# A change to a kernel

A Trainium2 kernel in Tile for eight cores. Each change is traced through the code before it is run; then its result is given, and at the end why.

## The inputs

From the reference program:

~~~python
kernel_name = 'mk_decoder_postln_d1_seqx_r8_86984d'
~~~

The reference program's inputs, by name, type and shape, before any split over the cores:

~~~text
x: bfloat16 [32, 56, 128]
ctx_768: bfloat16 [32, 1500, 96]
L0_attn_Wq: bfloat16 [16, 8, 128]
L0_attn_Wk: bfloat16 [4, 8, 128]
L0_attn_Wv: bfloat16 [4, 8, 128]
L0_attn_Wp: bfloat16 [128, 128]
L0_attn_bp: bfloat16 [128]
L0_xattn_Wq: bfloat16 [128, 512]
L0_xattn_Wk: bfloat16 [96, 512]
L0_xattn_Wv: bfloat16 [96, 512]
L0_xattn_Wo: bfloat16 [512, 128]
L0_xattn_bo: bfloat16 [128]
L0_ffn_gate_w: bfloat16 [128, 8]
L0_ffn_w_gate: bfloat16 [8, 128, 256]
L0_ffn_w_up: bfloat16 [8, 128, 256]
L0_ffn_w_down: bfloat16 [8, 256, 128]
L0_ffn_ws_gate: bfloat16 [128, 256]
L0_ffn_ws_up: bfloat16 [128, 256]
L0_ffn_ws_down: bfloat16 [256, 128]
~~~

## The kernel

This version passes the check below. Lines that stand in the diff are not repeated here, as marked.

~~~python
from concourse import mybir
from concourse.masks import make_identity
# ... lines 3 to 8 stand in the diff
NB, T, C = 4, 56, 128
NK, KP, KT, D = 1500, 125, 12, 96
HX = 8
QW = HX * T
EPS = 1e-5
def input_shard_spec():
    m = ("core_a", "core_b", "hbm")
    return {"x": (m, None, None), "ctx_768": (m, None, None)}
def kernel(tc, ins, outs):
# ... lines 18 to 24 stand in the diff
        pU = es.enter_context(tc.psum_pool(name="pU", bufs=2))
# ... lines 26 to 35 stand in the diff
        wp_n = cst.tile([128, C], BF, name="wp_n")
        xwq = cst.tile([128, 512], BF, name="xwq")
        xwk = cst.tile([D, 512], BF, name="xwk")
        xwv = cst.tile([D, 512], BF, name="xwv")
        xwo = cst.tile([128, 4, C], BF, name="xwo")
        bcol = cst.tile([128, 2], BF, name="bcol")
        ctxn = cst.tile([KP, NB, KT, D + 1], BF, name="ctxn")
        wg = cst.tile([128, 9, 256], BF, name="wg")
# ... lines 44 to 81 stand in the diff
        nc.sync.dma_start(out=wg[:, 0:8, :], in_=ins["L0_ffn_w_gate"][:, :, :].rearrange("e h d -> h e d"))
        nc.sync.dma_start(out=wg[:, 8, :], in_=ins["L0_ffn_ws_gate"][:, :])
        nc.sync.dma_start(out=wu[:, 0:8, :], in_=ins["L0_ffn_w_up"][:, :, :].rearrange("e h d -> h e d"))
# ... lines 85 to 375 stand in the diff
            cc.remote_dma_broadcast_einops(evB[:], resB[:].rearrange("p i c -> p (i c)"), remote_sem=sb, repeat="R p f -> S p R f")
            cc.wait_inc(sa, 16, acquire=[evA[:]])
            cc.wait_inc(sb, 16, acquire=[evB[:]])
        nc.sync.dma_start(out=of[0:112], in_=evA[:, :, 0:C])
        nc.scalar.dma_start(out=of[112:168], in_=evA[0:T, :, C : 2 * C])
        nc.sync.dma_start(out=of[168:224], in_=evB[:])
~~~

## The check

Each version is built for the chip and then run in the instruction-level simulator with its race detector on. The run must end, and the outputs must be finite and agree with the reference within bounds. A version can fail by a data race, a semaphore race, a deadlock, NaN or inf, wrong values, a read of memory that it has not written, or a refusal by the build. The simulator fills memory that was never written with NaN and refuses most reads of bytes that still belong to an earlier tile. Tile gives a tile its slot at its first write; tiles of one tag take their slots in the order in which the code first writes them, while other ready work may be reordered; a deadlock over slots is found when the kernel is built.

## Change 1, to the kernel above

~~~diff
--- before.py
+++ after.py
@@ -3,6 +3,7 @@
 BF = mybir.dt.bfloat16
 HF = mybir.dt.float16
 F32 = mybir.dt.float32
+PF = mybir.dt.float32
 ACT = mybir.ActivationFunctionType
 ALU = mybir.AluOpType
 AX = mybir.AxisListType
@@ -18,7 +19,9 @@
     nc = tc.nc
     x_in, ctx_in, out = ins["x"], ins["ctx_768"], outs[0]
     from contextlib import ExitStack
-    with ExitStack() as es:
+    ET = mybir.EngineType
+    ENGS = {ET.PE, ET.Activation, ET.DVE, ET.Pool, ET.SP}
+    with ExitStack() as es, ExitStack() as es2:
         cst = es.enter_context(tc.sbuf_pool(name="cst", bufs=1))
         wk = es.enter_context(tc.sbuf_pool(name="wk", bufs=2))
         pS = es.enter_context(tc.psum_pool(name="pS", bufs=2))
@@ -26,10 +29,11 @@
         pM = es.enter_context(tc.psum_pool(name="pM", bufs=2))
         def misc(dt=F32):
             return pM.tile([128, 512 if dt == F32 else 1024], dt, name="misc", tag="misc")
-        def ubank(dt=F32):
-            return pU.tile([128, 512 if dt == F32 else 1024], dt, name="U", tag="U")
+        def ubank(dt=F32, name="U"):
+            return pU.tile([128, 512 if dt == F32 else 1024], dt, name=name, tag="U")
         def big():
             return pS.tile([128, 2, 512], F32, name="big", tag="big")
+        es2.enter_context(tc.manual_schedule(engines=ENGS))
         xT = cst.tile([128, NB * T], BF, name="xT")
         wq_n = cst.tile([128, C], BF, name="wq_n")
         wkv_n = cst.tile([64, C], BF, name="wkv_n")
@@ -44,38 +48,55 @@
         wu = cst.tile([128, 9, 256], BF, name="wu")
         wd = cst.tile([128, 9, 2, C], BF, name="wd")
         gw = cst.tile([128, 8], BF, name="gw")
-        def load_ctx(b, eng):
-            eng.dma_start(out=ctxn[:, b, :, 0:D], in_=ctx_in[b].rearrange("(p t) d -> p t d", t=KT))
+        evA = cst.tile([112, 8, 2 * C], BF, name="evA")
+        evB = cst.tile([T, 8, C], BF, name="evB")
+        resA = cst.tile([112, 2, C], BF, name="resA")
+        resB = cst.tile([T, 1, C], BF, name="resB")
+        ones = cst.tile([128, 256], BF, name="ones")
+        warm = cst.tile([128, 8], F32, name="warm")
+        ident = cst.tile([128, 128], BF, name="ident")
+        caus = cst.tile([128, T], BF, name="caus")
+        id16 = cst.tile([128, 128], HF, name="id16")
+        Cm = cst.tile([128, 128], BF, name="Cm")
+        avg = cst.tile([128, 1], BF, name="avg")
+        wqT = cst.tile([128, 4, 4, 32], BF, name="wqT")
+        wkT = cst.tile([128, 4, 32], BF, name="wkT")
+        wvT = cst.tile([128, 32], BF, name="wvT")
+        kT = cst.tile([128, 2, 2, 64], HF, name="kT")
+        vr = cst.tile([128, 2, 4, 9], PF, name="vr")
+        mhalf = cst.tile([128, 1], F32, name="mhalf")
+        econ = cst.tile([128, 8], F32, name="econ")
         nc.scalar.dma_start(out=wq_n[:], in_=ins["L0_attn_Wq"][:, :, :].rearrange("h d c -> (h d) c"))
         nc.scalar.dma_start(out=wkv_n[0:32, :], in_=ins["L0_attn_Wk"][:, :, :].rearrange("h d c -> (h d) c"))
         nc.scalar.dma_start(out=wkv_n[32:64, :], in_=ins["L0_attn_Wv"][:, :, :].rearrange("h d c -> (h d) c"))
         nc.sync.dma_start_transpose(xT[:], x_in[:, :, :].rearrange("b q c -> (b q) c"))
-        warm = cst.tile([128, 8], F32, name="warm")
         nc.vector.memset(warm[:], 0.0)
-        nc.scalar.activation(warm[:, 0:4], warm[:, 4:8], ACT.Exp)
-        ident = cst.tile([128, 128], BF, name="ident")
-        make_identity(nc, ident[:])
-        ones = cst.tile([128, 512], BF, name="ones")
+        nc.vector.memset(ident[:], 0.0)
+        nc.vector.memset(caus[:], 0.0)
         nc.vector.memset(ones[:], 1.0)
         nc.vector.memset(ctxn[:, :, :, D : D + 1], 1.0)
-        load_ctx(0, nc.sync)
-        nc.sync.dma_start(out=xwq[:], in_=ins["L0_xattn_Wq"][:, :])
-        nc.sync.dma_start(out=xwk[:], in_=ins["L0_xattn_Wk"][:, :])
-        nc.sync.dma_start(out=wp_n[:], in_=ins["L0_attn_Wp"][:, :])
-        caus = cst.tile([128, T], BF, name="caus")
-        nc.vector.memset(caus[:], 0.0)
+        nc.scalar.activation(warm[:, 0:4], warm[:, 4:8], ACT.Exp)
+        nc.gpsimd.affine_select(out=ident[:], in_=ident[:], pattern=[[-1, 128]], compare_op=ALU.not_equal,
+                                fill=1.0, base=0, channel_multiplier=1)
         for b in range(2):
             nc.gpsimd.affine_select(
                 out=caus[64 * b : 64 * b + 64, :], in_=caus[64 * b : 64 * b + 64, :], pattern=[[1, T]],
                 compare_op=ALU.is_ge, fill=-1e30, base=0, channel_multiplier=-1)
-        nc.gpsimd.dma_start(out=bcol[:, 0:1], in_=ins["L0_attn_bp"][:].unsqueeze(1))
-        nc.gpsimd.dma_start(out=bcol[:, 1:2], in_=ins["L0_xattn_bo"][:].unsqueeze(1))
-        nc.gpsimd.dma_start(out=xwv[:], in_=ins["L0_xattn_Wv"][:, :])
-        nc.gpsimd.dma_start(out=xwo[:], in_=ins["L0_xattn_Wo"][:, :].rearrange("(j p) c -> p j c", p=128))
-        mhalf = cst.tile([128, 1], F32, name="mhalf")
         nc.gpsimd.memset(mhalf[:], -0.5)
-        econ = cst.tile([128, 8], F32, name="econ")
         nc.gpsimd.memset(econ[:], 2.718281828459045)
+        nc.gpsimd.memset(resA[:, 1, :], 0.0)
+        nc.gpsimd.memset(evA[0:1, 0, 0:2], 0.0)
+        nc.gpsimd.memset(evB[0:1, 0, 0:2], 0.0)
+        def load_ctx(b, eng):
+            eng.dma_start(out=ctxn[:, b, :, 0:D], in_=ctx_in[b].rearrange("(p t) d -> p t d", t=KT))
+        nc.sync.dma_start(out=wp_n[:], in_=ins["L0_attn_Wp"][:, :])
+        load_ctx(0, nc.sync)
+        nc.sync.dma_start(out=xwq[:], in_=ins["L0_xattn_Wq"][:, :])
+        nc.sync.dma_start(out=xwk[:], in_=ins["L0_xattn_Wk"][:, :])
+        nc.sync.dma_start(out=bcol[:, 0:1], in_=ins["L0_attn_bp"][:].unsqueeze(1))
+        nc.sync.dma_start(out=bcol[:, 1:2], in_=ins["L0_xattn_bo"][:].unsqueeze(1))
+        nc.sync.dma_start(out=xwo[:], in_=ins["L0_xattn_Wo"][:, :].rearrange("(j p) c -> p j c", p=128))
+        nc.sync.dma_start(out=xwv[:], in_=ins["L0_xattn_Wv"][:, :])
         for b in range(1, NB):
             load_ctx(b, nc.sync)
         nc.sync.dma_start(out=gw[:], in_=ins["L0_ffn_gate_w"][:, :])
@@ -85,291 +106,449 @@
         nc.sync.dma_start(out=wu[:, 8, :], in_=ins["L0_ffn_ws_up"][:, :])
         nc.sync.dma_start(out=wd[:, 0:8, :, :], in_=ins["L0_ffn_w_down"][:, :, :].rearrange("e (k p) h -> p e k h", p=128))
         nc.sync.dma_start(out=wd[:, 8, :, :], in_=ins["L0_ffn_ws_down"][:, :].rearrange("(k p) h -> p k h", p=128))
-        id16 = cst.tile([128, 128], HF, name="id16")
-        nc.vector.tensor_copy(id16[:], ident[:])
-        Cm = cst.tile([128, 128], BF, name="Cm")
-        nc.vector.tensor_scalar_add(Cm[:], ident[:], -1.0 / 128)
-        avg = cst.tile([128, 1], BF, name="avg")
+        nc.vector.memset(wqT[:], 0.0)
+        nc.vector.memset(wkT[:], 0.0)
+        nc.vector.memset(kT[:], 0.0)
+        nc.vector.memset(vr[:, :, :, 8:9], 1.0)
         nc.vector.memset(avg[:], 1.0 / 128)
-        wqT = cst.tile([128, 4, 4, 32], BF, name="wqT")
-        nc.vector.memset(wqT[:], 0.0)
-        wkT = cst.tile([128, 4, 32], BF, name="wkT")
-        nc.vector.memset(wkT[:], 0.0)
-        wvT = cst.tile([128, 32], BF, name="wvT")
-        kT = cst.tile([128, 2, 2, 64], HF, name="kT")
-        nc.vector.memset(kT[:], 0.0)
-        vr = cst.tile([128, 2, 4, 9], HF, name="vr")
-        nc.vector.memset(vr[:, :, :, 8:9], 1.0)
-        sel8 = cst.tile([8, 8, 128], BF, name="sel8")
-        pt = misc(BF)
-        nc.tensor.transpose(pt[:, 0:128], wq_n[:], ident[:])
-        nc.tensor.transpose(pt[:, 128:192], wkv_n[:], ident[0:64, 0:64])
-        nc.vector.tensor_copy(wqT[:, :, :, 0:8], pt[:, 0:128].rearrange("p (g h d) -> p h g d", g=4, h=4))
-        nc.scalar.copy(wkT[:, :, 0:8], pt[:, 128:160].rearrange("p (g d) -> p g d", g=4))
-        nc.scalar.copy(wvT[:], pt[:, 160:192])
-        def rstd(var, n):
-            ve = wk.tile([128, 1], F32, name="ve")
-            rs = wk.tile([128, 1], F32, name="rs")
-            nc.vector.tensor_scalar_add(ve[:n, :], var, EPS)
-            nc.gpsimd.tensor_tensor(rs[:n, :], ve[:n, :], mhalf[:n, :], op=ALU.pow)
-            return rs[:n, :]
-        def ln_t(po, n, bias, dst):
+        x1T = cst.tile([128, NB * T], HF, name="x1T")
+        qpT = cst.tile([D, NB, QW], HF, name="qpT")
+        M = cst.tile([128, HX, D], HF, name="M")
+        VO = cst.tile([D, HX, C], HF, name="VO")
+        WpC = cst.tile([64, 2, C], HF, name="WpC")
+        bias = cst.tile([128, 2], F32, name="bias")
+        ctxT = cst.tile([D, NB, KT, KP], BF, name="ctxT")
+        wt = cst.tile([128, 4, 3, 128], BF, name="wt")
+        x2T = cst.tile([128, NB, T], HF, name="x2T")
+        xw = cst.tile([128, 8, NB, T], HF, name="xw")
+        vcopy, acopy = nc.vector.tensor_copy, nc.scalar.copy
+        def dummies(n, w=256):
+            d = ubank()
+            for _ in range(n):
+                nc.tensor.matmul(d[:, 0:w], lhsT=ones[:, 0:128], rhs=ones[:, 0:w], start=True, stop=True)
+        def ln_t(po, n, bias, dst, fast):
             sq = wk.tile([128, 112], BF, name="sq")
-            nc.scalar.activation(sq[:, :n], po, ACT.Square, bias=bias)
             zb = wk.tile([128, 112], F32, name="zb")
-            nc.vector.tensor_scalar(zb[:, :n], po, bias, None, op0=ALU.add)
+            if fast:
+                nc.scalar.activation(sq[:, :n], po, ACT.Square, bias=bias)
+                nc.vector.tensor_scalar(zb[:, :n], po, bias, None, op0=ALU.add)
+            else:
+                nc.vector.tensor_scalar(zb[:, :n], po, bias, None, op0=ALU.add)
+                nc.vector.tensor_tensor(sq[:, :n], zb[:, :n], zb[:, :n], op=ALU.mult)
+            yield
             pv = misc()
             nc.tensor.matmul(pv[0:n, 0:1], lhsT=sq[:, :n], rhs=avg[:], start=True, stop=True)
             ve = wk.tile([128, 1], F32, name="ve")
             rs = wk.tile([128, 1], HF, name="rs16")
             nc.vector.tensor_scalar_add(ve[:n, :], pv[0:n, 0:1], EPS)
             nc.gpsimd.tensor_tensor(rs[:n, :], ve[:n, :], mhalf[:n, :], op=ALU.pow)
+            yield
+            yield
             pb = misc()
             nc.tensor.matmul(pb[:, 0:n], lhsT=rs[:n, :].to_broadcast([n, 128]), rhs=id16[0:n, 0:n], start=True, stop=True)
             nc.vector.tensor_tensor(dst, zb[:, :n], pb[:, 0:n], op=ALU.mult)
+            yield
         def layernorm(ps, dst, n):
             st = wk.tile([128, 6], F32, name="st")
             ag = wk.tile([128, 2], F32, name="ag")
+            ve = wk.tile([128, 1], F32, name="ve")
+            rs = wk.tile([128, 1], F32, name="rs")
             nc.vector.bn_stats(st[:n, :], ps)
             nc.vector.bn_aggr(ag[:n, :], st[:n, :])
-            rs = rstd(ag[:n, 1:2], n)
-            nc.vector.tensor_scalar(dst, ps, ag[:n, 0:1], rs, op0=ALU.subtract, op1=ALU.mult)
-        x1T = cst.tile([128, NB * T], HF, name="x1T")
-        qpT = cst.tile([D, NB, QW], HF, name="qpT")
-        M = cst.tile([128, HX, D], HF, name="M")
-        VO = cst.tile([D, HX, C], HF, name="VO")
-        WpC = cst.tile([64, 2, C], HF, name="WpC")
-        bias = cst.tile([128, 2], F32, name="bias")
-        def selfattn_scores(i):
+            nc.vector.tensor_scalar_add(ve[:n, :], ag[:n, 1:2], EPS)
+            nc.gpsimd.tensor_tensor(rs[:n, :], ve[:n, :], mhalf[:n, :], op=ALU.pow)
+            nc.vector.tensor_scalar(dst, ps, ag[:n, 0:1], rs[:n, :], op0=ALU.subtract, op1=ALU.mult)
+        def masks(S):
+            for g2 in range(2):
+                for b in range(2):
+                    nc.tensor.matmul(S[64 * b : 64 * b + 64, g2, 0:224], lhsT=ident[:, 64 * b : 64 * b + 64], rhs=caus[:].unsqueeze(1).to_broadcast([128, 4, T]), start=True, stop=False)
+        def qkv(i, alloc):
             xTi = xT[:, 112 * i : 112 * i + 112]
-            pq = misc()
+            pq = alloc()
             for h in range(4):
                 nc.tensor.matmul(pq[:, 112 * h : 112 * h + 112], lhsT=wqT[:, h, :, :].rearrange("p g d -> p (g d)"), rhs=xTi, start=True, stop=True)
-            pk = misc()
+            pk = alloc()
             nc.tensor.matmul(pk[:, 0:112], lhsT=wkT[:].rearrange("p g d -> p (g d)"), rhs=xTi, start=True, stop=True)
             for b in range(2):
                 nc.tensor.matmul(pk[64 * b : 64 * b + T, 128:160], lhsT=xT[:, 112 * i + T * b : 112 * i + T * b + T], rhs=wvT[:], start=True, stop=True)
+            return pq, pk
+        def qkv_copy(i, pq, pk, second):
             qT = wk.tile([128, 4, 112], HF, name="qT")
-            nc.vector.tensor_copy(qT[:, 0:2, :].rearrange("p h n -> p (h n)"), pq[:, 0:224])
-            nc.scalar.copy(qT[:, 2:4, :].rearrange("p h n -> p (h n)"), pq[:, 224:448])
-            nc.vector.tensor_copy(kT[:, i, :, 0:T], pk[:, 0:112].rearrange("p (b q) -> p b q", b=2))
+            vcopy(qT[:, 0:2, :].rearrange("p h n -> p (h n)"), pq[:, 0:224])
+            second(qT[:, 2:4, :].rearrange("p h n -> p (h n)"), pq[:, 224:448])
+            vcopy(kT[:, i, :, 0:T], pk[:, 0:112].rearrange("p (b q) -> p b q", b=2))
             for b in range(2):
                 r = slice(64 * b, 64 * b + T)
-                nc.vector.tensor_copy(vr[r, i, :, 0:8], pk[r, 128:160].rearrange("p (g d) -> p g d", g=4))
-            P = wk.tile([128, 4, 224], BF, name="P")
-            for gp in range(2):
-                S = big()
-                for g2 in range(2):
-                    for b in range(2):
-                        nc.tensor.matmul(S[64 * b : 64 * b + 64, g2, 0:224], lhsT=ident[:, 64 * b : 64 * b + 64], rhs=caus[:].unsqueeze(1).to_broadcast([128, 4, T]), start=True, stop=False)
-                for g2 in range(2):
-                    g = 2 * gp + g2
-                    r = slice(32 * g, 32 * g + 32)
-                    for b in range(2):
-                        nc.tensor.matmul(S[64 * b : 64 * b + 64, g2, 0:224], lhsT=kT[r, i, b, :], rhs=qT[r, :, T * b : T * b + T], start=False, stop=True, tile_position=(32 * g, 64 * b))
-                nc.scalar.activation(P[:, 2 * gp : 2 * gp + 2, :], S[:, :, 0:224], ACT.Exp, scale=8 ** -0.5)
-            return P
-        def selfattn_out(i, P):
-            nd = big()
-            for j in range(8):
+                second(vr[r, i, :, 0:8], pk[r, 128:160].rearrange("p (g d) -> p g d", g=4))
+            return qT
+        def qk(i, gp, S, qT):
+            for g2 in range(2):
+                g = 2 * gp + g2
+                r = slice(32 * g, 32 * g + 32)
+                for b in range(2):
+                    nc.tensor.matmul(S[64 * b : 64 * b + 64, g2, 0:224], lhsT=kT[r, i, b, :], rhs=qT[r, :, T * b : T * b + T], start=False, stop=True, tile_position=(32 * g, 64 * b))
+        def sexp(P, gp, S):
+            nc.scalar.activation(P[:, 2 * gp : 2 * gp + 2, :], S[:, :, 0:224], ACT.Exp, scale=8 ** -0.5)
+        def pv(i, P, nd, js):
+            for j in js:
                 for b in range(2):
                     r = slice(64 * b, 64 * b + T)
                     nc.tensor.matmul(nd[0:112, b, 9 * j : 9 * j + 9], lhsT=P[r, j // 2, 112 * (j % 2) : 112 * (j % 2) + 112], rhs=vr[r, i, j // 2, :], start=True, stop=True)
+        def selfout(i, nd, fast):
             ndv = nd[0:112, :, 0:72].rearrange("p b (j d) -> p b j d", d=9)
             rd = wk.tile([112, 2, 8], F32, name="rd")
             Z = wk.tile([112, 2, 8, 8], HF, name="Z")
             nc.vector.reciprocal(rd[:], ndv[:, :, :, 8])
             nc.vector.tensor_tensor(Z[:], ndv[:, :, :, 0:8], rd[:].unsqueeze(3).to_broadcast([112, 2, 8, 8]), op=ALU.mult)
+            yield
             pz = misc(HF)
             for b in range(2):
                 nc.tensor.transpose(pz[0:64, 112 * b : 112 * b + 112], Z[:, b, :, :].rearrange("p j d -> p (j d)"), id16[0:112, 0:112])
             ZT = wk.tile([64, 2, 2, T], HF, name="ZT")
-            nc.vector.tensor_copy(ZT[:].rearrange("p h b q -> p b h q"), pz[0:64, 0:224].rearrange("p (b h q) -> p b h q", b=2, h=2))
+            vcopy(ZT[:].rearrange("p h b q -> p b h q"), pz[0:64, 0:224].rearrange("p (b h q) -> p b h q", b=2, h=2))
+            yield
             po = misc()
             nc.tensor.matmul(po[:, 0:112], lhsT=Cm[:], rhs=xT[:, 112 * i : 112 * i + 112], start=True, stop=False)
             for h2 in range(2):
                 nc.tensor.matmul(po[:, 0:112], lhsT=WpC[:, h2, :], rhs=ZT[:, h2, :, :].rearrange("p b q -> p (b q)"), start=False, stop=(h2 == 1))
-            ln_t(po[:, 0:112], 112, bias[:, 0:1], x1T[:, 112 * i : 112 * i + 112])
+            yield from ln_t(po[:, 0:112], 112, bias[:, 0:1], x1T[:, 112 * i : 112 * i + 112], fast)
+        wp_r = cst.tile([128, 2, 8, 8], BF, name="wp_r")
         def wp_weights():
-            p = misc()
-            wp_r = cst.tile([128, 2, 8, 8], BF, name="wp_r")
-            nc.vector.tensor_copy(wp_r[:], wp_n[:].rearrange("c (j t d) -> c t j d", t=2, d=8))
+            p = ubank()
+            vcopy(wp_r[:], wp_n[:].rearrange("c (j t d) -> c t j d", t=2, d=8))
             for h2 in range(2):
                 nc.tensor.matmul(p[0:64, C * h2 : C * h2 + C], lhsT=wp_r[:, h2, :, :].rearrange("p j d -> p (j d)"), rhs=Cm[:], start=True, stop=True)
             nc.tensor.matmul(p[:, 256:258], lhsT=Cm[:], rhs=bcol[:], start=True, stop=True)
-            nc.vector.tensor_copy(WpC[:].rearrange("p a c -> p (a c)"), p[0:64, 0:256])
-            nc.vector.tensor_copy(bias[:], p[:, 256:258])
-        def qproj(i):
-            qp = big()
+            return p
+        def wp_copy(p):
+            vcopy(WpC[:].rearrange("p a c -> p (a c)"), p[0:64, 0:256])
+            vcopy(bias[:], p[:, 256:258])
+        def qproj_mm(i, qp):
             for h in range(HX):
                 nc.tensor.matmul(qp[0:D, h // 4, 112 * (h % 4) : 112 * (h % 4) + 112], lhsT=M[:, h, :], rhs=x1T[:, 112 * i : 112 * i + 112], start=True, stop=True)
-            for b in range(2):
-                for j in range(2):
-                    src = qp[0:D, j, 0:448].rearrange("p (h b q) -> p h b q", h=4, b=2)[:, :, b, :]
-                    dst = qpT[:, 2 * i + b, 224 * j : 224 * j + 224].rearrange("p (h q) -> p h q", h=4)
-                    (nc.scalar.copy if j else nc.vector.tensor_copy)(dst, src)
-        ctxT = cst.tile([D, NB, KT, KP], BF, name="ctxT")
-        def ctx_transpose(b):
+        def qproj_copy(i, b, j, qp, eng):
+            src = qp[0:D, j, 0:448].rearrange("p (h b q) -> p h b q", h=4, b=2)[:, :, b, :]
+            dst = qpT[:, 2 * i + b, 224 * j : 224 * j + 224].rearrange("p (h q) -> p h q", h=4)
+            eng(dst, src)
+        def qproj1():
+            for j in range(2):
+                p = misc()
+                for h in range(4):
+                    nc.tensor.matmul(p[0:D, 112 * h : 112 * h + 112], lhsT=M[:, 4 * j + h, :], rhs=x1T[:, 112:224], start=True, stop=True)
+                for b in range(2):
+                    src = p[0:D, 0:448].rearrange("p (h b q) -> p h b q", h=4, b=2)[:, :, b, :]
+                    vcopy(qpT[:, 2 + b, 224 * j : 224 * j + 224].rearrange("p (h q) -> p h q", h=4), src)
+                yield
+        def ctx_tr(b, h, alloc, eng):
+            p = alloc(BF)
+            pv = p[:, 0:768].rearrange("p (t k) -> p t k", k=128)
+            for t in range(6):
+                nc.tensor.transpose(pv[0:D, t, 0:KP], ctxn[:, b, 6 * h + t, 0:D], ident[0:KP, 0:KP])
+            eng(ctxT[:, b, 6 * h : 6 * h + 6, :], pv[0:D, :, 0:KP])
+        def ctx_gen(b):
             for h in range(2):
                 p = misc(BF)
                 pv = p[:, 0:768].rearrange("p (t k) -> p t k", k=128)
                 for t in range(6):
                     nc.tensor.transpose(pv[0:D, t, 0:KP], ctxn[:, b, 6 * h + t, 0:D], ident[0:KP, 0:KP])
-                nc.vector.tensor_copy(ctxT[:, b, 6 * h : 6 * h + 6, :], pv[0:D, :, 0:KP])
-        wt = cst.tile([128, 4, 3, 128], BF, name="wt")
-        def xw_transpose(k, w, n, eng):
-            p = ubank(BF)
+                vcopy(ctxT[:, b, 6 * h : 6 * h + 6, :], pv[0:D, :, 0:KP])
+                yield
+        def xw_tr(k, w, n, eng, alloc):
+            p = alloc(BF)
             for j in range(4):
                 nc.tensor.transpose(p[:, 128 * j : 128 * j + n], w[0:n, 128 * j : 128 * j + 128], ident[0:n, 0:n])
             eng(wt[:, :, k, 0:n], p[:, 0:512].rearrange("p (j c) -> p j c", j=4)[:, :, 0:n])
-        def m_weights():
-            xw_transpose(0, xwq, 128, nc.scalar.copy)
-            xw_transpose(1, xwk, D, nc.vector.tensor_copy)
-            for t in range(2):
-                pm = ubank()
-                r = slice(64 * t, 64 * t + 64)
-                for j in range(4):
-                    nc.tensor.matmul(pm[:, D * j : D * j + D], lhsT=wt[r, j, 0, :], rhs=wt[r, j, 1, 0:D], start=True, stop=True)
-                (nc.scalar.copy if t else nc.vector.tensor_copy)(M[:].rearrange("p (j t) d -> p t j d", t=2)[:, t], pm[:, 0 : 4 * D].rearrange("p (j d) -> p j d", j=4))
-        def vo_weights():
+        def m_half(t, eng, alloc):
+            pm = alloc()
+            r = slice(64 * t, 64 * t + 64)
+            for j in range(4):
+                nc.tensor.matmul(pm[:, D * j : D * j + D], lhsT=wt[r, j, 0, :], rhs=wt[r, j, 1, 0:D], start=True, stop=True)
+            eng(M[:].rearrange("p (j t) d -> p t j d", t=2)[:, t], pm[:, 0 : 4 * D].rearrange("p (j d) -> p j d", j=4))
+        def vo_gen():
             ws = wk.tile([128, 4], F32, name="ws")
             nc.vector.reduce_sum(ws[:], xwo[:], axis=AX.X)
             nc.vector.tensor_scalar(ws[:], ws[:], 1.0 / C, None, op0=ALU.mult)
             xwoC = cst.tile([128, 4, C], HF, name="xwoC")
+            yield
             nc.vector.tensor_tensor(xwoC[:], xwo[:], ws[:].unsqueeze(2).to_broadcast([128, 4, C]), op=ALU.subtract)
-            xw_transpose(2, xwv, D, nc.vector.tensor_copy)
+            xw_tr(2, xwv, D, vcopy, misc)
+            yield
             for t in range(2):
-                pv = ubank()
+                p = misc()
                 r = slice(64 * t, 64 * t + 64)
                 for j in range(4):
-                    nc.tensor.matmul(pv[0:D, C * j : C * j + C], lhsT=wt[r, j, 2, 0:D], rhs=xwoC[r, j, :], start=True, stop=True)
-                nc.vector.tensor_copy(VO[:].rearrange("p (j t) d -> p t j d", t=2)[:, t], pv[0:D, :].rearrange("p (j d) -> p j d", j=4))
-        x2T = cst.tile([128, NB, T], HF, name="x2T")
-        def cross(b):
-            U = ubank()
-            for t2 in range(KT // 2):
-                S = big()
-                for k in range(2):
-                    nc.tensor.matmul(S[0:KP, k, 0:QW], lhsT=ctxT[:, b, 2 * t2 + k, :], rhs=qpT[:, b, :], start=True, stop=True)
-                P = wk.tile([KP, 2, QW], BF, name="Px", bufs=4)
-                nc.scalar.activation(P[:], S[0:KP, :, 0:QW], ACT.Exp, scale=64 ** -0.5)
-                for k in range(2):
-                    t = 2 * t2 + k
-                    for j in range(4):
-                        nc.tensor.matmul(U[0:112, 97 * j : 97 * j + 97], lhsT=P[:, k, 112 * j : 112 * j + 112], rhs=ctxn[:, b, t, :], start=(t == 0 and j == 0), stop=(t == KT - 1), skip_group_check=True)
-            return U
-        def cross_out(b, U):
+                    nc.tensor.matmul(p[0:D, C * j : C * j + C], lhsT=wt[r, j, 2, 0:D], rhs=xwoC[r, j, :], start=True, stop=True)
+                vcopy(VO[:].rearrange("p (j t) d -> p t j d", t=2)[:, t], p[0:D, :].rearrange("p (j d) -> p j d", j=4))
+                yield
+        def cross_out(b, U, fast):
             Uv = U[0:112, 0:388].rearrange("p (j d) -> p j d", d=97)
             rd = wk.tile([112, 4], F32, name="rdx")
             nc.vector.reciprocal(rd[:], Uv[:, :, 96])
             Un = wk.tile([112, 4, D], HF, name="Un")
             nc.vector.tensor_tensor(Un[:], Uv[:, :, 0:D], rd[:].unsqueeze(2).to_broadcast([112, 4, D]), op=ALU.mult)
+            yield
+            yield
             pu = misc(HF)
             for j in range(4):
                 nc.tensor.transpose(pu[0:D, 112 * j : 112 * j + 112], Un[:, j, :], id16[0:112, 0:112])
             UT = wk.tile([D, QW], HF, name="UT")
-            nc.vector.tensor_copy(UT[:], pu[0:D, 0:QW])
+            vcopy(UT[:], pu[0:D, 0:QW])
+            yield
             po = misc()
             nc.tensor.matmul(po[:, 0:T], lhsT=id16[:], rhs=x1T[:, T * b : T * b + T], start=True, stop=False)
             for h in range(HX):
                 nc.tensor.matmul(po[:, 0:T], lhsT=VO[:, h, :], rhs=UT[:, T * h : T * h + T], start=False, stop=(h == HX - 1))
-            ln_t(po[:, 0:T], T, bias[:, 1:2], x2T[:, b, :])
-        xw = cst.tile([128, 8, NB, T], HF, name="xw")
-        def router(b):
+            yield from ln_t(po[:, 0:T], T, bias[:, 1:2], x2T[:, b, :], fast)
+        def router(b, fast):
             x2b = x2T[:, b, :]
             pl = misc()
             nc.tensor.matmul(pl[0:T, 0:8], lhsT=x2b, rhs=gw[:], start=True, stop=True)
-            lg = wk.tile([T, 8], F32, name="lg")
-            nc.vector.tensor_copy(lg[:], pl[0:T, 0:8])
             mx = wk.tile([T, 8], F32, name="mx")
-            nc.vector.max(mx[:], lg[:])
+            nc.vector.max(mx[:], pl[0:T, 0:8])
             sh = wk.tile([T, 8], F32, name="sh")
-            nc.vector.tensor_scalar(sh[:], lg[:], mx[:, 0:1], None, op0=ALU.subtract)
+            nc.vector.tensor_scalar(sh[:], pl[0:T, 0:8], mx[:, 0:1], None, op0=ALU.subtract)
+            mk = wk.tile([T, 8], F32, name="mk")
+            nc.vector.tensor_scalar(mk[:], pl[0:T, 0:8], mx[:, 1:2], None, op0=ALU.is_ge)
             e = wk.tile([T, 8], F32, name="e")
-            nc.gpsimd.tensor_tensor(e[:], econ[0:T, :], sh[:], op=ALU.pow)
             s8 = wk.tile([T, 1], F32, name="s8")
-            nc.vector.reduce_sum(s8[:], e[:], axis=AX.X)
+            if fast:
+                th = wk.tile([T, 8], F32, name="th")
+                nc.scalar.activation(th[:], sh[:], ACT.Tanh, scale=0.5)
+                yield
+                dt_ = wk.tile([T, 8], F32, name="dt_")
+                nc.vector.tensor_scalar(dt_[:], th[:], -1.0, 1.0, op0=ALU.mult, op1=ALU.add)
+                nc.vector.reciprocal(dt_[:], dt_[:])
+                nc.vector.scalar_tensor_tensor(e[:], th[:], 1.0, dt_[:], op0=ALU.add, op1=ALU.mult, accum_out=s8[:])
+            else:
+                nc.gpsimd.tensor_tensor(e[:], econ[0:T, :], sh[:], op=ALU.pow)
+                yield
+                yield
+                yield
+                nc.vector.reduce_sum(s8[:], e[:], axis=AX.X)
             em = wk.tile([T, 8], F32, name="em")
             s2 = wk.tile([T, 1], F32, name="s2")
-            nc.vector.scalar_tensor_tensor(em[:], lg[:], mx[:, 1:2], e[:], op0=ALU.is_ge, op1=ALU.mult, accum_out=s2[:])
+            nc.vector.scalar_tensor_tensor(em[:], mk[:], 1.0, e[:], op0=ALU.mult, op1=ALU.mult, accum_out=s2[:])
             dn = wk.tile([T, 1], F32, name="dn")
             nc.vector.scalar_tensor_tensor(dn[:], s8[:], 1e-20, s2[:], op0=ALU.mult, op1=ALU.add)
             rc = wk.tile([T, 1], F32, name="rc")
             nc.vector.reciprocal(rc[:], dn[:])
             w = wk.tile([T, 8], HF, name="w")
             nc.vector.tensor_scalar(w[:], em[:], rc[:], None, op0=ALU.mult)
-            pw = misc(HF)
-            nc.tensor.transpose(pw[0:8, 0:T], w[:], id16[0:T, 0:T])
-            wT = wk.tile([8, T], HF, name="wT")
-            nc.vector.tensor_copy(wT[:], pw[0:8, 0:T])
+            yield
+            yield
             pb = misc()
             for e_ in range(8):
-                nc.tensor.matmul(pb[:, T * e_ : T * e_ + T], lhsT=sel8[:, e_, :], rhs=wT[:], start=True, stop=True)
+                nc.tensor.matmul(pb[:, T * e_ : T * e_ + T], lhsT=w[:, e_ : e_ + 1].to_broadcast([T, 128]), rhs=id16[0:T, 0:T], start=True, stop=True)
             nc.vector.tensor_tensor(
                 xw[:, :, b, :], pb[:, 0:QW].rearrange("p (e q) -> p e q", e=8),
                 x2b.unsqueeze(1).to_broadcast([128, 8, T]), op=ALU.mult)
-        def ffn(b0, b1, every, cc_tag):
+            yield
+        def post(b, U, fast=False):
+            yield from cross_out(b, U, fast)
+            yield from router(b, fast)
+        ORDER = [8, 0, 1, 2, 3, 4, 5, 6, 7]
+        def gates(b0, b1, sgs):
             n = (b1 - b0) * T
             x2f = x2T[:, b0:b1, :].rearrange("p b q -> p (b q)")
-            tiles = [(o, min(112, n - o)) for o in range(0, n, 112)]
-            sgs = {}
-            order = [8, 0, 1, 2, 3, 4, 5, 6, 7]
             for p in range(5):
-                es_ = order[2 * p : 2 * p + 2]
+                es_ = ORDER[2 * p : 2 * p + 2]
                 G = big()
                 for i, e in enumerate(es_):
                     for k in range(2):
                         nc.tensor.matmul(G[:, i, n * k : n * k + n], lhsT=wg[:, e, 128 * k : 128 * k + 128], rhs=x2f, start=True, stop=True)
-                sg = wk.tile([128, 2, 2 * n], BF, name=f"sg{cc_tag}", bufs=5)
+                sg = wk.tile([128, 2, 2 * n], BF, name=f"sg{b0}", bufs=5)
                 m = len(es_)
                 nc.scalar.activation(sg[:, 0:m, :], G[:, 0:m, 0 : 2 * n], ACT.Silu)
                 for i, e in enumerate(es_):
                     sgs[e] = sg[:, i, :]
-            y = ubank()
-            for i, (o, w) in enumerate(tiles):
+                yield
+        def tiles_of(n):
+            return [(o, min(112, n - o)) for o in range(0, n, 112)]
+        def resid(b0, b1, y):
+            n = (b1 - b0) * T
+            x2f = x2T[:, b0:b1, :].rearrange("p b q -> p (b q)")
+            for i, (o, w) in enumerate(tiles_of(n)):
                 nc.tensor.matmul(y[0:w, C * i : C * i + C], lhsT=x2f[:, o : o + w], rhs=ident[:], start=(i == 0), stop=False, skip_group_check=True)
-            for e in order:
+        def experts(b0, b1, sgs, y):
+            n = (b1 - b0) * T
+            x2f = x2T[:, b0:b1, :].rearrange("p b q -> p (b q)")
+            prev = None
+            def down(hid, e):
+                for k in range(2):
+                    for i, (o, w) in enumerate(tiles_of(n)):
+                        nc.tensor.matmul(y[0:w, C * i : C * i + C], lhsT=hid[:, k, o : o + w], rhs=wd[:, e, k, :], start=False, stop=(e == 7 and k == 1), skip_group_check=True)
+            for e in ORDER:
                 u = misc()
                 xe = x2f if e == 8 else xw[:, e, b0:b1, :].rearrange("p b q -> p (b q)")
                 for k in range(2):
                     nc.tensor.matmul(u[:, n * k : n * k + n], lhsT=wu[:, e, 128 * k : 128 * k + 128], rhs=xe, start=True, stop=True)
-                hid = wk.tile([128, 2, n], HF, name=f"hid{cc_tag}", bufs=3)
+                hid = wk.tile([128, 2, n], HF, name=f"hid{b0}", bufs=3)
                 nc.vector.tensor_tensor(hid[:].rearrange("p k n -> p (k n)"), u[:, 0 : 2 * n], sgs[e], op=ALU.mult)
-                for k in range(2):
-                    for i, (o, w) in enumerate(tiles):
-                        nc.tensor.matmul(y[0:w, C * i : C * i + C], lhsT=hid[:, k, o : o + w], rhs=wd[:, e, k, :], start=False, stop=(e == 7 and k == 1), skip_group_check=True)
-            for i, (o, w) in enumerate(tiles):
-                layernorm(y[0:w, C * i : C * i + C], every[0:w, i, :], w)
-        P0 = selfattn_scores(0)
-        wp_weights()
-        selfattn_out(0, P0)
-        m_weights()
-        ctx_transpose(0)
-        qproj(0)
-        P1 = selfattn_scores(1)
-        selfattn_out(1, P1)
-        ctx_transpose(1)
-        vo_weights()
-        nc.gpsimd.memset(sel8[:], 0.0)
-        nc.gpsimd.affine_select(out=sel8[:], in_=sel8[:], pattern=[[1, 8], [0, 128]],
-                                compare_op=ALU.not_equal, fill=1.0, base=0, channel_multiplier=-1)
-        for b in range(NB):
-            U = cross(b)
-            if b == 0:
-                qproj(1)
-                ctx_transpose(2)
-                ctx_transpose(3)
-            cross_out(b, U)
-            router(b)
-        resA = cst.tile([112, 2, C], BF, name="resA")
-        resB = cst.tile([T, 1, C], BF, name="resB")
-        nc.gpsimd.memset(resA[:, 1, :], 0.0)
-        ffn(0, 3, resA, "A")
-        ffn(3, 4, resB, "B")
-        evA = cst.tile([112, 8, 2 * C], BF, name="evA")
-        evB = cst.tile([T, 8, C], BF, name="evB")
+                if prev:
+                    down(*prev)
+                prev = (hid, e)
+                yield
+            down(*prev)
+            yield
+        def drive(*gens):
+            gens = [g for g in gens]
+            while gens:
+                for g in list(gens):
+                    if next(g, "end") == "end":
+                        gens.remove(g)
+        dummies(9)
+        pt = misc(BF)
+        nc.tensor.transpose(pt[:, 0:128], wq_n[:], ident[:])
+        vcopy(wqT[:, :, :, 0:8], pt[:, 0:128].rearrange("p (g h d) -> p h g d", g=4, h=4))
+        SA, SB = big(), big()
+        masks(SA)
+        nc.tensor.transpose(pt[:, 128:192], wkv_n[:], ident[0:64, 0:64])
+        acopy(wkT[:, :, 0:8], pt[:, 128:160].rearrange("p (g d) -> p g d", g=4))
+        acopy(wvT[:], pt[:, 160:192])
+        nc.vector.tensor_scalar_add(Cm[:], ident[:], -1.0 / 128)
+        vcopy(id16[:], ident[:])
+        pq, pk = qkv(0, misc)
+        qT0 = qkv_copy(0, pq, pk, acopy)
+        masks(SB)
+        P0 = wk.tile([128, 4, 224], PF, name="P")
+        qk(0, 0, SA, qT0)
+        sexp(P0, 0, SA)
+        qk(0, 1, SB, qT0)
+        sexp(P0, 1, SB)
+        pq, pk = qkv(1, ubank)
+        qT1 = qkv_copy(1, pq, pk, vcopy)
+        nd = big()
+        pv(0, P0, nd, range(0, 4))
+        wpp = wp_weights()
+        pv(0, P0, nd, range(4, 8))
+        g0 = selfout(0, nd, True)
+        next(g0)
+        wp_copy(wpp)
+        xw_tr(0, xwq, 128, acopy, ubank)
+        next(g0)
+        xw_tr(1, xwk, D, acopy, ubank)
+        next(g0)
+        SA1 = big()
+        masks(SA1)
+        qk(1, 0, SA1, qT1)
+        P1 = wk.tile([128, 4, 224], PF, name="P")
+        sexp(P1, 0, SA1)
+        next(g0)
+        m_half(0, vcopy, ubank)
+        m_half(1, acopy, ubank)
+        ctx_tr(0, 0, ubank, vcopy)
+        SB1 = big()
+        masks(SB1)
+        qk(1, 1, SB1, qT1)
+        drive(g0)
+        qp = big()
+        qproj_mm(0, qp)
+        qproj_copy(0, 0, 0, qp, vcopy)
+        qproj_copy(0, 0, 1, qp, acopy)
+        sexp(P1, 1, SB1)
+        ctx_tr(0, 1, ubank, vcopy)
+        qproj_copy(0, 1, 0, qp, vcopy)
+        qproj_copy(0, 1, 1, qp, vcopy)
+        Us, Ps, Ss = {}, {}, {}
+        NS = NB * KT // 2
+        def emit_S(s):
+            b, t2 = divmod(s, KT // 2)
+            S = big()
+            for k in range(2):
+                nc.tensor.matmul(S[0:KP, k, 0:QW], lhsT=ctxT[:, b, 2 * t2 + k, :], rhs=qpT[:, b, :], start=True, stop=True)
+            Ss[s] = S
+        def emit_exp(s):
+            P = wk.tile([KP, 2, QW], BF, name="Px", bufs=4)
+            nc.scalar.activation(P[:], Ss.pop(s)[0:KP, :, 0:QW], ACT.Exp, scale=64 ** -0.5)
+            Ps[s] = P
+        def emit_U(s):
+            b, t2 = divmod(s, KT // 2)
+            if t2 == 0:
+                Us[b] = ubank()
+            U, P = Us[b], Ps.pop(s)
+            for k in range(2):
+                t = 2 * t2 + k
+                for j in range(4):
+                    nc.tensor.matmul(U[0:112, 97 * j : 97 * j + 97], lhsT=P[:, k, 112 * j : 112 * j + 112], rhs=ctxn[:, b, t, :], start=(t == 0 and j == 0), stop=(t == KT - 1), skip_group_check=True)
+        def pair1():
+            nd1 = misc()
+            for b in range(2):
+                r = slice(64 * b, 64 * b + T)
+                for j in range(8):
+                    nc.tensor.matmul(nd1[0:112, 72 * b + 9 * j : 72 * b + 9 * j + 9], lhsT=P1[r, j // 2, 112 * (j % 2) : 112 * (j % 2) + 112], rhs=vr[r, 1, j // 2, :], start=True, stop=True)
+            rd = wk.tile([112, 2, 8], F32, name="rd")
+            Z = wk.tile([112, 2, 8, 8], HF, name="Z")
+            ndv = nd1[0:112, 0:144].rearrange("p (b j d) -> p b j d", b=2, d=9)
+            nc.vector.reciprocal(rd[:], ndv[:, :, :, 8])
+            nc.vector.tensor_tensor(Z[:], ndv[:, :, :, 0:8], rd[:].unsqueeze(3).to_broadcast([112, 2, 8, 8]), op=ALU.mult)
+            yield
+            pz = misc(HF)
+            for b in range(2):
+                nc.tensor.transpose(pz[0:64, 112 * b : 112 * b + 112], Z[:, b, :, :].rearrange("p j d -> p (j d)"), id16[0:112, 0:112])
+            ZT = wk.tile([64, 2, 2, T], HF, name="ZT")
+            vcopy(ZT[:].rearrange("p h b q -> p b h q"), pz[0:64, 0:224].rearrange("p (b h q) -> p b h q", b=2, h=2))
+            yield
+            po = misc()
+            nc.tensor.matmul(po[:, 0:112], lhsT=Cm[:], rhs=xT[:, 112:224], start=True, stop=False)
+            for h2 in range(2):
+                nc.tensor.matmul(po[:, 0:112], lhsT=WpC[:, h2, :], rhs=ZT[:, h2, :, :].rearrange("p b q -> p (b q)"), start=False, stop=(h2 == 1))
+            yield from ln_t(po[:, 0:112], 112, bias[:, 0:1], x1T[:, 112:224], False)
+        def chain0():
+            yield from pair1()
+            yield from qproj1()
+        def prep0():
+            yield from ctx_gen(1)
+            yield from vo_gen()
+            yield from ctx_gen(2)
+            yield from ctx_gen(3)
+        queues = [[chain0()], [prep0()]]
+        def step():
+            for q in queues:
+                if q and next(q[0], "end") == "end":
+                    q.pop(0)
+        emit_S(0)
+        emit_exp(0)
+        for s in range(NS):
+            if s + 1 < NS:
+                emit_S(s + 1)
+                emit_exp(s + 1)
+            step()
+            emit_U(s)
+            if s % 6 == 5 and s != NS - 1:
+                queues[0].append(post(s // 6, Us[s // 6]))
+            step()
+        while any(queues):
+            step()
+        sgA, sgB = {}, {}
+        gA = gates(0, 3, sgA)
+        p3 = post(3, Us[3], True)
+        next(p3)
+        next(gA)
+        next(p3)
+        next(gA)
+        next(p3)
+        next(gA)
+        next(p3)
+        next(gA)
+        yA, yB = ubank(), None
+        resid(0, 3, yA)
+        xA = experts(0, 3, sgA, yA)
+        for _ in range(10):
+            next(xA, 0)
+            next(p3, 0)
+            next(gA, 0)
+        drive(p3)
+        drive(gates(3, 4, sgB))
+        drive(xA)
+        for i, (o, w) in enumerate(tiles_of(168)):
+            layernorm(yA[0:w, C * i : C * i + C], resA[0:w, i, :], w)
+        yB = ubank()
+        resid(3, 4, yB)
+        drive(experts(3, 4, sgB, yB))
+        layernorm(yB[0:T, 0:C], resB[:, 0, :], T)
         grp = [list(range(8))]
         of = out[:, :, :].flatten().rearrange("(r t c) -> t r c", r=8, c=C)
+        es2.close()
         with tc.collective(replica_groups=grp, shared_outs=[evA[:], evB[:]], sems=2) as cc:
             sa, sb = cc.sems
             cc.remote_dma_broadcast_einops(evA[:], resA[:].rearrange("p i c -> p (i c)"), remote_sem=sa, repeat="R p f -> S p R f")
~~~

### Trace

1. Hunks in order.
   - Constants: `PF` = float32.
   - Header: `es2` and `tc.manual_schedule(engines=ENGS)`; `ubank` gains `name`.
   - Setup: constant tiles move up, `ones` shrinks to 256 columns, memsets of `evA`/`evB` corners are added, and input DMAs move from `gpsimd` to `sync`. `vr` becomes PF.
   - Body: the phases become generators over tags `big` (2 slots of 2 banks), `U` (2 banks) and `misc` (2 banks). `P` becomes PF, `sel8` goes, the last router uses Tanh, and `pair1` puts its sums in one `misc` bank.
   - Tail: `gates`/`experts` are split, and `es2.close()` precedes the collective.

2. Are the moved constants written before use? `ident` and `caus` are memset, then selected on `gpsimd`. `dummies(9)` reads `ones[:, 0:256]`, exactly its width. `Cm` and `id16` are written before `qkv_copy`, and their first readers come in `wp_weights` and `selfout`. `bcol`, `wp_n`, `xwo` and `xwv` each have one DMA writer above their readers. `vr[:, :, :, 8:9]` is memset and columns 0:8 come from `second(vr[r, ...])`; only rows `r` are read. Every byte read has a printed writer.

3. `big` under fixed order. SA and SB take both slots. `nd` follows `sexp(P0, 0, SA)`; SA1 follows `sexp(P0, 1, SB)`. SB1 follows the reads of `nd` in the first `next(g0)`. `qp` follows `sexp(P1, 0, SA1)`. `emit_S(0)` follows `sexp(P1, 1, SB1)`, and `emit_S(1)` follows the four `qproj_copy` calls. From there each S has its exp issued directly after it. No slot is held for a later reader.

4. `U`, where a cycle could form. The dummies' bank has no later reader. `qkv(1, ubank)` takes two, both read in `qkv_copy`. `wpp` stays live only until `wp_copy`, before two `xw_tr` banks are needed. Us[0] is written at s=0, Us[1] at s=6, Us[2] at s=12, Us[3] at s=18. Step numbers are 2s+1 and 2s+2. `chain0` has 6+2 yields and ends on step 9. `post(0)` is appended at s=5 and reads Us[0] on step 12, before s=12. It has 7+6 yields and ends on step 25, so `post(1)` reads Us[1] on step 26, at s=12. `post(2)` begins on step 40 and is drained by `while any(queues)`. Then `yA` takes the bank of Us[2], and `yB` that of Us[3], read in the first `next(p3)`. No deadlock here.

5. Data order across the generators. `ctx_gen(1)` finishes on step 2, before `emit_S(6)` at s=5. `vo_gen` takes steps 3 to 6, before the first VO read on step 15. `ctx_gen(2)` and `ctx_gen(3)` take 7 to 10 and `qproj1` takes 7 and 8, all before `emit_S(12)` at s=11. Each `misc` tile is written and read between two yields, `u` in `experts` included. `hid` lives one trip longer, with 3 buffers.

6. Tail. `gA` gives sg pairs {8,0}, {1,2}, {3,4}, {5,6} in four calls and {7} in the first loop trip; expert 7 comes on trip 9. `p3` needs 11 yields: 4 before the loop, the rest inside it. `gates(3, 4)` follows `drive(p3)`, so x2T[:, 3] has been written.

7. Router arithmetic. With th = tanh(s/2), (1+th)/(1-th) = exp(s). Here s ≤ 0 keeps 1-th within [1, 2], so the reciprocal is finite. `w[:, e_:e_+1].to_broadcast([T, 128])` against `id16[0:T, 0:T]` puts w[q, e] on all 128 rows, which is what `sel8` did. `mk` times `e` equals the old masked form.

8. Are the new operands legal? P and vr are both float32, so the product is not mixed. VectorE reads of `pl` are single PSUM tensor inputs. P grows by 2 × 1792 bytes per partition, which is small.

9. PSUM within one engine. In `pv` for pair 0, b selects both the row half of P and the bank: `nd[0:112, b, 9 * j : 9 * j + 9]`. `m_half` and `vo_gen` likewise take a fresh bank for each 64-row half. In `qk`, g2 selects the bank for each row group. In `pair1` this separation is gone: `nd1 = misc()` is one 2 KiB bank, b=0 uses `r` = 0:56 and writes columns 0:72, and b=1 uses `r` = 64:120 and writes columns 72:144, on the same partitions 0:112.

10. Does anything order the two halves? On PE the trips run (b=0, j=0) to (b=0, j=7), columns 63:72, then (b=1, j=0), columns 72:81. K=56 starting at 0 and at 64 gives two row tiles of one tiling mode. Both share lhsT width 112 and all four quadrants. The Trainium skill's PSUM page says different row tiles may not access one bank at the same time, that hardware does not arbitrate, and that software must synchronise them. Its measurement is an error at 4 or more fp32 columns per matmul; here there are 9. Between (0,7) and (1,0) there is no instruction on another engine, no read of `nd1` and no wait. Queue order is all that Tile gives these two TensorE writes, and it does not cover this case.

11. Could the float32 operands close it? They are self-loading matmuls, which may lengthen the gap, but the Trainium skill does not say that float32 row tiles exclude each other. The `yield` and `reciprocal` come only after all sixteen matmuls. Disjoint columns do not help, because a collision goes by bank and quadrant. The suspicion stays open.

12. Remaining places. The `evA` corner memset and the peers' writes are separated by the collective's own entry with `shared_outs`; how it signals readiness is not printed. In U and y one `start=True` opens the bank and the others add to or overwrite cleared columns, as each bank has one accumulation sequence.

13. Weighing: slots, order, values and space all close. The one unclosed access is the b=0 to b=1 handover in `pair1`, two row tiles writing one PSUM bank with nothing between them. The forecast is a PSUM bank conflict there, reported as a race. The doubt is whether the check exempts fp32 matmuls.

Verdict before the run: it fails with a data race (chance of passing: 46 in 100).

### Result

The version failed with a data race.

~~~text
concourse.bass_interp.WorkerRaceCondition: Worker process crashed during simulation: 1 (exit code 1), 2 (exit code 1), 3 (exit code 1), 4 (exit code 1), 5 (exit code 1), 6 (exit code 1), 7 (exit code 1), 8 (exit code 1)
Worker 1 raised bass_rust.PsumBankConflict: PSUM bank conflict (core 0): PE WRITE(misc_404) and the earlier PE WRITE(misc_404) both use PSUM bank 7, partitions 0-31, and nothing orders them: the earlier instruction is PE instruction #238 and engine PE is only synchronized with PE instructions through #222. PSUM collision: two Tensor Engine matmuls from different row tiles (stationary operands at SBUF partitions 0 and 64, tiling mode 64x128) write the same PSUM bank quadrant (partitions 0-111 and 0-111) without ordering. The PE array runs different row tiles of one tiling mode concurrently; on  [cut]
Prior Instruction I-412 :  PE Matmult out=[dt.float32@misc_404_set+63:[[512, 112], [1, 9]]] in=[dt.float32@vr_140_set+63:[[72, 56], [1, 9]], dt.float32@P_332_set+784:[[896, 56], [1, 112]]] start_tensor_calc=True stop_tensor_calc=True tile_size=(64, 128) tile_position=(0, 0)  layer=timed_kernel
Current Instruction I-413 :  PE Matmult out=[dt.float32@misc_404_set+72:[[512, 112], [1, 9]]] in=[dt.float32@vr_140_set+4644:[[72, 56], [1, 9]], dt.float32@P_332_set+57344:[[896, 56], [1, 112]]] start_tensor_calc=True stop_tensor_calc=True tile_size=(64, 128) tile_position=(64, 0)  layer=timed_kernel
Prior Instruction Traceback:
File "kernel.py", line 515, in kernel
step()
File "kernel.py", line 507, in step
if q and next(q[0], "end") == "end":
File "kernel.py", line 497, in chain0
yield from pair1()
File "kernel.py", line 478, in pair1
nc.tensor.matmul(nd1[0:112, 72 * b + 9 * j : 72 * b + 9 *
~~~

## Trying a fix

Steps 9 and 10 found it. I-412 is `pair1` with b=0, j=7, columns 63:72, position (0, 0); I-413 is b=1, j=0, columns 72:81, position (64, 0). Both write misc_404 in bank 7, with PE synchronized only through #222. Each row half needs its own bank.

~~~diff
--- before.py
+++ after.py
@@ -472,14 +472,14 @@
                     nc.tensor.matmul(U[0:112, 97 * j : 97 * j + 97], lhsT=P[:, k, 112 * j : 112 * j + 112], rhs=ctxn[:, b, t, :], start=(t == 0 and j == 0), stop=(t == KT - 1), skip_group_check=True)
         def pair1():
-            nd1 = misc()
+            rd = wk.tile([112, 2, 8], F32, name="rd")
+            Z = wk.tile([112, 2, 8, 8], HF, name="Z")
             for b in range(2):
+                nd1 = misc()
                 r = slice(64 * b, 64 * b + T)
                 for j in range(8):
-                    nc.tensor.matmul(nd1[0:112, 72 * b + 9 * j : 72 * b + 9 * j + 9], lhsT=P1[r, j // 2, 112 * (j % 2) : 112 * (j % 2) + 112], rhs=vr[r, 1, j // 2, :], start=True, stop=True)
-            rd = wk.tile([112, 2, 8], F32, name="rd")
-            Z = wk.tile([112, 2, 8, 8], HF, name="Z")
-            ndv = nd1[0:112, 0:144].rearrange("p (b j d) -> p b j d", b=2, d=9)
-            nc.vector.reciprocal(rd[:], ndv[:, :, :, 8])
-            nc.vector.tensor_tensor(Z[:], ndv[:, :, :, 0:8], rd[:].unsqueeze(3).to_broadcast([112, 2, 8, 8]), op=ALU.mult)
+                    nc.tensor.matmul(nd1[0:112, 9 * j : 9 * j + 9], lhsT=P1[r, j // 2, 112 * (j % 2) : 112 * (j % 2) + 112], rhs=vr[r, 1, j // 2, :], start=True, stop=True)
+                ndv = nd1[0:112, 0:72].rearrange("p (j d) -> p j d", d=9)
+                nc.vector.reciprocal(rd[:, b, :], ndv[:, :, 8])
+                nc.vector.tensor_tensor(Z[:, b, :, :], ndv[:, :, 0:8], rd[:, b, :].unsqueeze(2).to_broadcast([112, 8, 8]), op=ALU.mult)
             yield
             pz = misc(HF)
~~~

Each half now writes one `misc` tile, and the two consecutive tiles take the two different banks of `pM`. Each is read by `reciprocal` and `tensor_tensor` before the next is written, so no slot is held for a later reader and the yields are unchanged. The later `misc` tiles shift by one slot, which the readers' waits cover. `Z` keeps its layout. What remains is a second fault after this point that the first run never reached, in the router or the collective. Chance of passing: 85 in 100.

The patched version passed the check.

The run confirms that one bank per row half removes the conflict; it was not run on a chip. It is a cure, and float32 `P` and `vr` stay. It gives up the single `misc` bank and joint normalization. The phrase "before the next is written" holds for the order of the code, not in time: the tile for b=1 lies in the other bank and need not wait for the reads of b=0's tile. "Each row half needs its own bank" is too strict: a wait for the first half's last matmul before the second half's first one would also order the writes. No other printed place shows the slip.

## Why change 1 failed

Two matmuls from different row tiles of one tiling mode must not write one bank quadrant without an order between them; the message and the Trainium skill's PSUM page both say so. Before the change `nd = big()` gave two banks, and `b` chose between them. For such pairs of row tiles the page records `PSUM_COLLISION`, status 1004, on a chip at 4 or more fp32 columns. This kernel on a chip: not run.

The trace in hindsight. The cause was reached. Step 10 decided it by finding nothing but queue order at the handover, and step 9 prepared it by contrasting `nd1` with the bank index of the pair-0 code.

Recounted, these hold: `chain0` has 6+2 yields and `post` 7+6; VO is first read on step 15; `p3` has 11 yields; P grows by 2 × 1792 bytes. One detail of step 2 is false: `bcol` has two DMA writers, one for column 0:1 and one for column 1:2, not one. Both stand above `wp_weights`, its reader, so the step's conclusion holds.

The first result settles the doubt of steps 11 and 13: float32 operands do not exempt the pair in the checker. Step 12 rested on unprinted collective signalling and named no fault there. The patched version keeps those lines and passed.

To carry over. When a change lets matmuls from different row tiles of one tiling mode (here stationary operands at SBUF partitions 0 and 64) write one PSUM bank, check that they write different quadrants of it or that a wait for the earlier one's completion separates them; otherwise give each row tile its own bank. Disjoint columns and PE queue order do not suffice.
